# A change to a kernel

A Trainium2 kernel in raw Bass. Each change is traced through the code before it is run; then its result is given, and at the end why.

## The inputs

From the reference program:

~~~python
kernel_name = 'mk_sandwich_d1_jaxref_r4_0dc602'
_drawn_inputs = setup_inputs
def setup_inputs(seed: int=0):
    np.random.seed(seed)
    _w = jnp.asarray
    def _L0_attn_setup():
        import jax, jax.numpy as jnp
        import numpy as np
        D_MODEL = 256
        NUM_HEADS = 16
        D_K = D_MODEL // NUM_HEADS
        B, S = (4, 512)
        key = jax.random.key(seed)
        k1, k2, k3 = jax.random.split(key, 3)
        x = jax.random.normal(k1, (B, S, D_MODEL), dtype=jnp.float32)
        w_qkv = jax.random.normal(k2, (3, NUM_HEADS, D_K, D_MODEL), dtype=jnp.float32) / np.sqrt(D_MODEL)
        w_o = jax.random.normal(k3, (D_MODEL, D_MODEL), dtype=jnp.float32) / np.sqrt(D_MODEL)
        return {'x': x, 'w_qkv': w_qkv, 'w_o': w_o}
    _L0_attn_in = _L0_attn_setup()
    def _L0_ffn_setup():
        import jax, jax.numpy as jnp
        import numpy as np
        D_MODEL, D_FF, RANK = (256, 1024, 64)
        B, S = (4, 1024)
        key = jax.random.key(seed)
        ks = jax.random.split(key, 7)
        return {'x': jax.random.normal(ks[0], (B, S, D_MODEL), dtype=jnp.float32), 'U1': jax.random.normal(ks[1], (D_MODEL, RANK), dtype=jnp.float32) * 0.02, 'V1': jax.random.normal(ks[2], (RANK, D_FF), dtype=jnp.float32) * 0.02, 'b1': jnp.zeros((D_FF,), dtype=jnp.float32), 'U2': jax.random.normal(ks[3], (D_FF, RANK), dtype=jnp.float32) * 0.02, 'V2': jax.random.normal(ks[4], (RANK, D_MODEL), dtype=jnp.float32) * 0.02, 'b2': jnp.zeros((D_MODEL,), dtype=jnp.float32)}
    _L0_ffn_in = _L0_ffn_setup()
    _d = {'L0_attn_x': _L0_attn_in['x'], 'L0_attn_w_qkv': _L0_attn_in['w_qkv'], 'L0_attn_w_o': _L0_attn_in['w_o'], 'L0_ffn_U1': _L0_ffn_in['U1'], 'L0_ffn_V1': _L0_ffn_in['V1'], 'L0_ffn_b1': _L0_ffn_in['b1'], 'L0_ffn_U2': _L0_ffn_in['U2'], 'L0_ffn_V2': _L0_ffn_in['V2'], 'L0_ffn_b2': _L0_ffn_in['b2']}
    _x0 = _d['L0_attn_x']
    _d['L0_attn_x'] = jax.random.normal(jax.random.fold_in(jax.random.key(seed), 1), (8, 1024, 256), dtype=_x0.dtype)
    del _x0
    return _d
def setup_inputs(seed=0):
    import zlib
    import numpy as np
    out = dict(_drawn_inputs(seed))
    spreads = {'L0_ffn_b1': (0.0, 0.1), 'L0_ffn_b2': (0.0, 0.1)}
    factors = {'L0_ffn_U1': 3.59, 'L0_ffn_V1': 3.605}
    for name, (base, spread) in spreads.items():
        noise = np.random.default_rng([zlib.crc32(name.encode()), seed]).standard_normal(out[name].shape)
        drawn = base * np.exp(spread * noise) if base else spread * noise
        out[name] = jnp.asarray(drawn.astype(out[name].dtype))
    for name, factor in factors.items():
        out[name] = (out[name] * factor).astype(out[name].dtype)
    return out
~~~

## The kernel

This version passes the check below. Parts that the changes do not touch are left out, as marked.

~~~python
from contextlib import ExitStack
# ... lines 2 to 8 stand in the diff
P = 128
DK = 16
QUAD = 4
# ... lines 12 to 18 stand in the diff
    H = D // DK
    RANK = u1.shape[1]
    FF = v1.shape[1]
    NT = S // P
    NC = S // CH
    TC = CH // P
    KD = D // P
    NF = FF // P
    NQ = H // QUAD
    HT = P // DK
    VW = DK + 1
    STEPS = [(c, kt) for c in range(NC) for kt in range(TC * (c + 1))]
    NS = len(STEPS)
    TOTAL = NQ * NS
    def width(k):
        c, kt = STEPS[k]
        first = max(c * CH, kt * P)
        return first, (c + 1) * CH - first
    def diagonal(k):
        c, kt = STEPS[k]
        return kt >= TC * c
    def diagonals(s):
        return sum(diagonal(t % NS) for t in range(s))
    UNITS = [(i, j) for i in range(NT) for j in range(QUAD)]
    SPREAD = 9
    _cols = [width(k)[1] for k in range(SPREAD)]
    _all = sum(i + 1 for i, j in UNITS)
    UNITS_AT, _n, _done = [], 0, 0
    for k in range(SPREAD):
        goal = _all * sum(_cols[:k + 1]) / sum(_cols)
        here = []
        while _n < len(UNITS) and (_done < goal - 0.5 or k == SPREAD - 1):
            here.append(UNITS[_n])
            _done += UNITS[_n][0] + 1
            _n += 1
        UNITS_AT.append(here)
    UNITS_AT += [[] for _ in range(NS - SPREAD)]
    NU = len(UNITS)
    ctx = ExitStack()
    def sb(name, shape, dt=F32):
        return ctx.enter_context(nc.sbuf_tensor(name, shape, dt))
    sems = []
    def sem(name):
        s = ctx.enter_context(nc.semaphore(name))
        sems.append(s)
        return s
    with ctx:
        wqkv = sb("wqkv", [P, KD, 3 * D])
        wo = sb("wo", [P, KD, D])
        u1s = sb("u1s", [P, KD, RANK])
        v1s = sb("v1s", [RANK, FF])
        b1s = sb("b1s", [P, NF])
        u2s = sb("u2s", [P, NF, RANK])
        v2s = sb("v2s", [2 * RANK, D])
        b2s = sb("b2s", [P, D])
        ident = sb("ident", [P, P])
        mask = sb("mask", [P, S], BF16)
# ... lines 76 to 88 stand in the diff
        xres = sb("xres", [P, NT, D])
        y = sb("y", [P, NT, D])
        x2T = sb("x2T", [P, KD, CH])
        lowT = sb("lowT", [RANK, CH])
        hid = sb("hid", [P, NF, CH])
        attT = hid[:, :, :].rearrange("p f n -> p (f n)")[:, 0:KD * S].rearrange("p (k n) -> p k n", k=KD)
        backT = sb("backT", [2 * RANK, CH])
        bst = sb("bst", [P, 4, TC, 6])
        mv = sb("mv", [P, 4, TC, 2])
        rstd = sb("rstd", [P, 4, TC])
        ps_max = ctx.enter_context(nc.psum_tensor("ps_max", [P, 2, S], F32))
        ps_st = ctx.enter_context(nc.psum_tensor("ps_st", [P, 2, CH], F32))
        ps_pv = ctx.enter_context(nc.psum_tensor("ps_pv", [P, CH], F32))
        ps_side = ctx.enter_context(nc.psum_tensor("ps_side", [P, CH], F32))
        w_loaded = sem("w_loaded")
        consts_set = sem("consts_set")
        xin_loaded = [sem(f"xin_loaded{c}") for c in range(NC)]
        xres_loaded = sem("xres_loaded")
        max_full = sem("max_full")
        max_read = sem("max_read")
        st_full = sem("st_full")
        exp_done = sem("exp_done")
        masked = sem("masked")
        pv_done = sem("pv_done")
# ... lines 113 to 122 stand in the diff
        mrow_set = sem("mrow_set")
# ... lines 124 to 130 stand in the diff
            at = [[] for _ in range(TOTAL + 2)]
            at[0] += [("v", 0), ("v", 1)]
            at[3] += [("v", 2)]
            at[4] += [("v", 3)]
            for g in range(NQ):
                if g < NQ - 1 or nxt:
                    at[NS * g + SPREAD] += [("m", g)]
                at[NS * g + 6] += [("o", g, 0)]
                at[min(NS * (g + 1) + 1, TOTAL)] += [("o", g, 1)]
            if prev:
                at[1] += [("attT", 0, 0), ("attT", 0, 1)]
                at[2] += [("attT", 1, 0), ("attT", 1, 1)]
                for w in range(4):
                    at[4 + w] += [("wo", w)]
                slot = 12
                for c in range(NC):
                    for job in ffn(c):
                        at[slot] += [job]
                        slot += 1
            if nxt:
                for n, job in enumerate([("xT", c, kt) for c in range(NC) for kt in range(KD)]):
                    at[8 + n] += [job]
                for n, job in enumerate(way_in(0)):
                    at[12 + n] += [job]
                for n, job in enumerate(way_in(1)):
                    at[27 + 2 * n] += [job]
            return at
        def ffn(c):
            return ([("x2T", c, kt) for kt in range(KD)] + [("low", c)]
                    + [("hid", c, f) for f in range(NF)] + [("back", c), ("res", c, 0), ("res", c, 1)])
        def stats_at(prev, nxt):
            t = []
            if nxt:
                t += [(3, 0, 0), (5, 0, 1)]
            if prev:
                t += [(6, 1, 0), (8, 1, 1), (9, 2, 0), (10, 2, 1), (26, 3, 0), (40, 3, 1)]
            return sorted(t)
        def norms_at(prev, nxt):
            t = []
            if nxt:
                t += [(4, 0, 0), (6, 0, 1)]
            if prev:
                t += [(7, 1, 0), (8, 1, 1), (10, 2, 0), (11, 2, 1), (27, 3, 0), (41, 3, 1)]
            return sorted(t)
        def number(at):
            return {job: n for n, job in enumerate(j for jobs in at for j in jobs)}
        def block(b, prev, main, nxt, at, stats, norms, units_at):
            place = number(at)
            last = len(at)
            def m_jobs_before(n):
                return sum(1 for j in list(place)[:n] if j[0] == "m")
            def pe_program(pe):
                unit = 0
                def scores_for_max(g, i, j):
# ... lines 185 to 196 stand in the diff
                    g, k = divmod(s, NS)
                    c, kt = STEPS[k]
                    q0, n = width(k)
# ... lines 200 to 208 stand in the diff
                    q0, n = width(k)
                    pe.wait_ge(exp_done, QUAD * (s + 1))
                    if diagonal(k):
                        pe.wait_ge(masked, diagonals(s + 1))
                    if kt == 0 and NC * g + c >= 1:
                        pe.wait_ge(acc_read, NC * g + c)
                    if g == 0 and kt % 2 == 0:
                        pe.wait_ge(side_free, place[("v", kt // 2)] + 1)
                    for j in range(QUAD):
                        h = QUAD * g + j
                        mm = nc.tensor.matmul(ps_pv[32 * j:32 * j + 32, q0 - c * CH:q0 - c * CH + n],
                                              vaug[:, kt, h * VW:h * VW + 32], prob[:, s % RING, j, 0:n],
                                              start=(kt == 0), stop=(kt == TC * (c + 1) - 1))
                    mm.then_inc(pv_done, 1)
                def job(what, *a):
                    n = place[(what, *a)]
                    if n:
                        pe.wait_ge(side_free, n)
                    mm = None
                    if what in ("xT", "attT", "x2T"):
                        c, kt = a
                        if what == "attT":
# ... lines 231 to 237 stand in the diff
                    elif what == "qk":
                        tile, which, c = a
                        col = which * D + tile * P
                        for kt in range(KD):
                            mm = nc.tensor.matmul(ps_side[:, :], wqkv[:, kt, col:col + P],
                                                  xnT[:, kt, c * CH:(c + 1) * CH], start=(kt == 0), stop=(kt == KD - 1))
                    elif what in ("v", "wo"):
                        w, = a
                        src, wt, col = (xnT, wqkv, 2 * D) if what == "v" else (attT, wo, 0)
                        for t in range(2):
                            for kt in range(KD):
                                t0 = (2 * w + t) * P
                                mm = nc.tensor.matmul(ps_side[:, t * D:(t + 1) * D], src[:, kt, t0:t0 + P],
                                                      wt[:, kt, col:col + D], start=(kt == 0), stop=(kt == KD - 1))
                    elif what == "m":
                        pe.wait_ge(max_read, NU * (m_jobs_before(n) + 1))
                        mm = nc.tensor.transpose(ps_side[0:QUAD * NT, 0:P], rmax[:, :], ident[:, :])
                    elif what == "o":
                        g, c = a
                        pe.wait_ge(acc_read, NC * g + c + 1)
                        for t in range(TC):
                            mm = nc.tensor.transpose(ps_side[:, t * P:(t + 1) * P],
                                                     oacc[:, c, t * P:(t + 1) * P], ident[:, :])
                    elif what == "low":
                        c, = a
                        for kt in range(KD):
                            mm = nc.tensor.matmul(ps_side[0:RANK, :], u1s[:, kt, :], x2T[:, kt, :],
                                                  start=(kt == 0), stop=(kt == KD - 1))
                    elif what == "hid":
                        c, f = a
                        mm = nc.tensor.matmul(ps_side[:, :], v1s[:, f * P:(f + 1) * P], lowT[:, :], start=True, stop=True)
                    elif what == "back":
                        c, = a
                        pe.wait_ge(gelu_done, c + 1)
                        for f in range(NF):
                            r = RANK * (f % 2)
                            mm = nc.tensor.matmul(ps_side[r:r + RANK, :], u2s[:, f, :], hid[:, f, :],
                                                  start=(f < 2), stop=(f >= NF - 2))
                    elif what == "res":
                        c, w = a
                        for t in range(2):
                            t0 = (2 * w + t) * P
                            mm = nc.tensor.matmul(ps_side[:, t * D:(t + 1) * D], backT[:, t0:t0 + P], v2s[:, :],
                                                  start=True, stop=True)
                    mm.then_inc(side_full, 1)
                for s in range(last):
                    if main and s < TOTAL:
                        g, k = divmod(s, NS)
                        units = units_at[s]
                        g_next = (g + 1) % NQ
                        if k == 0 and units:
                            if g_next in (0, NQ - 1):
                                pe.wait_ge(stacked[g_next], 16 * STACK_DMAS)
                        if k == 0 and g >= 1:
                            pe.wait_ge(mrow_set, 16 * MROW_DMAS * g)
                        done = 0
                        for j in range(QUAD):
                            scores(s, j)
                            upto = len(units) * (j + 1) // QUAD
                            for i, jj in units[done:upto]:
# ... lines 298 to 301 left out
                    elif main and s == TOTAL:
                        times_v(TOTAL - 1)
                    elif not main:
                        if units_at[s]:
                            pe.wait_ge(stacked[0], 16 * STACK_DMAS)
                        for i, jj in units_at[s]:
                            scores_for_max(0, i, jj)
                    for j in at[s]:
                        job(*j)
            def act_program(act):
                highs = 0
                def exponentials(s):
                    g, k = divmod(s, NS)
                    _, n = width(k)
                    if s >= RING:
                        act.wait_ge(pv_done, s - RING + 1)
                    for j in range(QUAD):
                        u = QUAD * s + j
                        act.wait_ge(st_full, u + 1)
                        nc.scalar.activation(prob[:, s % RING, j, 0:n], ps_st[:, u % 2, 0:n], ACT.Exp,
                                             scale=float(DK) ** -0.5).then_inc(exp_done, 1)
                def outputs(s):
                    g, k = divmod(s, NS)
                    c, kt = STEPS[k]
                    if kt != TC * (c + 1) - 1:
                        return
                    act.wait_ge(pv_done, s + 1)
                    if g:
                        act.wait_ge(side_full, place[("o", g - 1, c)] + 1)
                    nc.scalar.activation(oacc[:, c, :], ps_pv[:, :], ACT.Copy).then_inc(acc_read, 1)
                def job(what, *a):
                    nonlocal highs
                    n = place[(what, *a)]
                    if what in ("o", "res"):
                        return
                    act.wait_ge(side_full, n + 1)
                    if what in ("xT", "attT", "x2T"):
                        c, kt = a
                        dst = {"xT": xnT, "attT": attT, "x2T": x2T}[what]
                        c0 = 0 if what == "x2T" else c * CH
# ... lines 342 to 349 stand in the diff
                    elif what == "v":
                        w, = a
                        nc.scalar.activation(
                            vaug[:, 2 * w:2 * w + 2, 0:H * VW].rearrange("p t (h e) -> p t h e", e=VW)[:, :, :, 0:DK],
                            ps_side[:, :].rearrange("p (t h e) -> p t h e", t=2, e=DK), ACT.Copy).then_inc(side_free, 1)
                    elif what == "wo":
                        w, = a
                        nc.scalar.activation(y[:, 2 * w:2 * w + 2, :].rearrange("p t d -> p (t d)"), ps_side[:, :],
                                             ACT.Copy).then_inc(side_free, 1)
                    elif what == "m":
                        before = m_jobs_before(n)
                        if before:
                            act.wait_ge(mrow_set, 16 * MROW_DMAS * before)
                        nc.scalar.activation(mrow[:, 0, :], ps_side[0:QUAD * NT, 0:P], ACT.Copy,
                                             scale=-1.0).then_inc(high_done, 1)
                        highs += 1
                    elif what == "low":
                        nc.scalar.activation(lowT[:, :], ps_side[0:RANK, :], ACT.Copy).then_inc(side_free, 1)
                    elif what == "hid":
                        c, f = a
                        nc.scalar.activation(hid[:, f, :], ps_side[:, :], ACT.Identity,
                                             bias=b1s[:, f:f + 1]).then_inc(side_free, 1)
                        if f == NF - 1:
                            act.wait_ge(side_free, n + 1)
                            flat = hid[:, :, :].rearrange("p f n -> p (f n)")
                            nc.scalar.activation(flat, flat, ACT.Gelu_apprx_tanh).then_inc(gelu_done, 1)
                    elif what == "back":
                        nc.scalar.activation(backT[:, :], ps_side[:, :], ACT.Copy).then_inc(side_free, 1)
                for s in range(last):
                    if main and s < TOTAL:
                        exponentials(s)
                        if s >= 1:
                            outputs(s - 1)
                    elif main and s == TOTAL:
                        outputs(TOTAL - 1)
                    for j in at[s]:
                        job(*j)
            def dve_program(dve):
# ... lines 388 to 393 stand in the diff
                    ins.then_inc(dve_step, 1)
                    return steps
                def maxima(i, j):
                    nonlocal unit
                    dve.wait_ge(max_full, unit + 1)
                    keys = (i + 1) * P
                    nc.vector.tensor_tensor_reduce(
                        out=ps_max[:, unit % 2, 0:keys], in0=ps_max[:, unit % 2, 0:keys], in1=mask[:, S - keys:S], scale=1.0,
                        scalar=NEG, op0=ALU.add, op1=ALU.max,
                        accum_out=rmax[:, j * NT + i:j * NT + i + 1]).then_inc(max_read, 1)
                    unit += 1
                def statistics(n, c):
                    if n == 0:
                        dve.wait_ge(xin_loaded[c], 16)
                        src = xin
                    elif n == 1:
# ... lines 410 to 422 stand in the diff
                    for t in range(TC):
                        ins = nc.vector.bn_aggr(mv[:, n, t, :], bst[:, n, t, :])
# ... lines 425 to 446 stand in the diff
                        tiles = ps_side[:, :].rearrange("p (t j e) -> p t j e", t=TC, e=32)
                        at_ = step(nc.vector.reciprocal(rden[:, :, :], tiles[:, :, :, DK]))
                        dve.wait_ge(dve_step, at_)
                        nc.vector.tensor_tensor(
                            att[:, TC * c:TC * (c + 1), g * QUAD * DK:(g + 1) * QUAD * DK]
                            .rearrange("p t (j e) -> p t j e", e=DK),
                            tiles[:, :, :, 0:DK], rden[:, :, :].unsqueeze(3).to_broadcast([P, TC, QUAD, DK]),
                            ALU.mult).then_inc(side_free, 1)
                    elif what == "res":
                        c, w = a
                        dve.wait_ge(side_full, n + 1)
                        t0 = TC * c + 2 * w
                        nc.vector.tensor_tensor(y[:, t0:t0 + 2, :], ps_side[:, :].rearrange("p (t d) -> p t d", t=2),
                                                b2s[:, :].unsqueeze(1).to_broadcast([P, 2, D]),
                                                ALU.add).then_inc(side_free, 1)
                for s in range(last):
                    if s < len(units_at):
                        for i, j in units_at[s]:
# ... lines 465 to 470 stand in the diff
            def pool_program(pool):
                steps = 0
                def step(ins):
                    nonlocal steps
                    steps += 1
                    ins.then_inc(pool_step, 1)
                    return steps
                def mask_diagonal(s):
                    pool.wait_ge(exp_done, QUAD * (s + 1))
# ... lines 480 to 535 stand in the diff
                      .then_inc(xres_loaded, 16)
                if nxt:
                    bn = b + 1
                    for c in range(NC):
                        sl = slice(TC * c, TC * (c + 1))
                        src = x_b[bn] if isinstance(bn, int) else x_b[bass.ds(bn, 1)][0]
# ... lines 542 to 565 stand in the diff
                if main:
                    sp.wait_ge(stacked[NQ - 1], 16 * STACK_DMAS)
                if nxt:
                    for g in range(NQ - 1):
                        sp.wait_ge(stacked[g], 16 * STACK_DMAS)
                if ms:
                    sp.wait_ge(mrow_set, 16 * MROW_DMAS * ms)
                if prev:
                    sp.wait_ge(stored, 16 * NC)
            for s_ in sems:
                nc.sync.sem_clear(s_)
            nc.all_engine_barrier()
            with nc.Block() as blk:
                blk.tensor(pe_program)
                blk.scalar(act_program)
# ... lines 581 to 587 stand in the diff
                loads = [(wqkv, w_qkv_t.rearrange("(k p) m -> p k m", p=P)), (wo, w_o_t.rearrange("(k p) m -> p k m", p=P)),
                         (u1s, u1.rearrange("(k p) r -> p k r", p=P)), (v1s, v1), (b1s, b1_t),
                         (u2s, u2.rearrange("(f p) r -> p f r", p=P)),
                         (v2s[0:RANK, :], v2), (v2s[RANK:2 * RANK, :], v2),
                         (b2s, b2.partition_broadcast(P)), (ident, ident_in)]
                for dst, src in loads:
                    sp.dma_start(dst[:], src).then_inc(w_loaded, 16)
                sp.wait_ge(w_loaded, 16 * len(loads))
# ... lines 596 to 604 stand in the diff
            def _(pool):
                nc.gpsimd.memset(mask[:, :], 0.0).then_inc(consts_set, 1)
                pool.wait_ge(consts_set, 1)
                tri = mask[:, S - P:S]
                nc.gpsimd.affine_select(out=tri, in_=tri, compare_op=ALU.is_ge, fill=NEG, base=0,
                                        pattern=[[-1, P]], channel_multiplier=1)
        at = [[("xT", c, kt) for c in range(NC) for kt in range(KD)], way_in(0), way_in(1), [], [("m", NQ - 1)]]
        units = [[], [], [], UNITS, []]
        block(-1, False, False, True, at, [(0, 0, 0), (0, 0, 1)], [(0, 0, 0), (0, 0, 1)], units)
        def full(b, prev, nxt):
            units_at = []
            for s in range(TOTAL):
                g, k = divmod(s, NS)
                units_at.append(UNITS_AT[k] if g < NQ - 1 or nxt else [])
            block(b, prev, True, nxt, schedule(prev, nxt), stats_at(prev, nxt), norms_at(prev, nxt), units_at)
        full(0, False, True)
        with nc.Fori(1, B - 1) as b:
            full(b, True, True)
        full(B - 1, True, False)
        at = [[("attT", c, kt) for c in range(NC) for kt in range(KD)] + [("wo", w) for w in range(4)]]
        at += [ffn(0), [], ffn(1), []]
        block(B, True, False, False, at,
              [(0, 1, 0), (0, 1, 1), (0, 2, 0), (0, 2, 1), (2, 3, 0), (4, 3, 1)],
              [(0, 1, 0), (0, 1, 1), (0, 2, 0), (0, 2, 1), (2, 3, 0), (4, 3, 1)], [[] for _ in at])
def kernel(L0_attn_x, L0_attn_w_qkv, L0_attn_w_o, L0_ffn_U1, L0_ffn_V1, L0_ffn_b1, L0_ffn_U2, L0_ffn_V2, L0_ffn_b2):
    import numpy as np
    from concourse import bacc
    from concourse.bass_utils import run_bass_kernel_spmd
    x = np.ascontiguousarray(L0_attn_x)
    d = x.shape[-1]
    arrays = {
        "x": x,
        "w_qkv_t": np.ascontiguousarray(np.asarray(L0_attn_w_qkv).reshape(3 * d, d).T),
        "w_o_t": np.ascontiguousarray(np.asarray(L0_attn_w_o).T),
        "u1": np.ascontiguousarray(L0_ffn_U1),
        "v1": np.ascontiguousarray(L0_ffn_V1),
        "b1_t": np.ascontiguousarray(np.asarray(L0_ffn_b1).reshape(-1, P).T),
        "u2": np.ascontiguousarray(L0_ffn_U2),
        "v2": np.ascontiguousarray(L0_ffn_V2),
        "b2": np.ascontiguousarray(L0_ffn_b2),
        "ident_in": np.eye(P, dtype=np.float32),
    }
    nc = bacc.Bacc("TRN2", target_bir_lowering=False, num_devices=1)
    args = [nc.dram_tensor(n + "_dram", list(a.shape), mybir.dt.from_np(a.dtype), kind="ExternalInput").ap()
            for n, a in arrays.items()]
    out = nc.dram_tensor("out_dram", list(x.shape), F32, kind="ExternalOutput").ap()
    build(nc, *args, out)
    return run_bass_kernel_spmd(nc, [{n + "_dram": a for n, a in arrays.items()}], core_ids=[0]).results[0]["out_dram"]
~~~

## The check

Each version is built for the chip and then run in the instruction-level simulator with its race detector on. The run must end, and the outputs must be finite and agree with the reference within bounds. A version can fail by a data race, a semaphore race, a deadlock, NaN or inf, wrong values, a read of memory that it has not written, or a refusal by the build. The simulator fills memory that was never written with NaN and refuses most reads of bytes that still belong to an earlier tile.

## Change 1, to the kernel above

~~~diff
--- before.py
+++ after.py
@@ -2,7 +2,6 @@
 import concourse.bass as bass
 from concourse import mybir
 F32 = mybir.dt.float32
-F32R = mybir.dt.float32r
 BF16 = mybir.dt.bfloat16
 ALU = mybir.AluOpType
 ACT = mybir.ActivationFunctionType
@@ -12,7 +11,9 @@
 CH = 512
 EPS = 1e-5
 NEG = -3.0e38
-STACK = 3 * DK
+Q_PARTS = ((0, 3), (0, 2), (0, 1))
+K_PARTS = ((0, 3), (1, 2), (2, 1))
+STACK = 6 * DK
 RING = 3
 def build(nc, x, w_qkv_t, w_o_t, u1, v1, b1_t, u2, v2, b2, ident_in, out):
     B, S, D = x.shape
@@ -76,13 +77,14 @@
         mhalf = sb("mhalf", [P, NT])
         xin = sb("xin", [P, NT, D])
         xnT = sb("xnT", [P, KD, S])
-        parts = sb("parts", [P, 2, 2, S], F32R)
-        qst = sb("qst", [P, NQ, 2, S], F32R)
-        kst = sb("kst", [P, NQ, 2, S], F32R)
+        parts = sb("parts", [P, 2, 3, S], BF16)
+        rest = sb("rest", [P, 2, CH])
+        qst = sb("qst", [P, NQ, QUAD, S], BF16)
+        kst = sb("kst", [P, NQ, QUAD, S], BF16)
         vaug = sb("vaug", [P, NT, H * VW + DK])
         prob = sb("prob", [P, RING, QUAD, CH])
         rmax = sb("rmax", [P, QUAD * NT])
-        mrow = sb("mrow", [QUAD * NT, 2, P], F32R)
+        mrow = sb("mrow", [QUAD * NT, 2, P], BF16)
         oacc = sb("oacc", [P, 2, CH])
         rden = sb("rden", [P, TC, QUAD])
         att = sb("att", [P, NT, D])
@@ -113,10 +115,14 @@
         acc_read = sem("acc_read")
         side_full = sem("side_full")
         side_free = sem("side_free")
+        split_done = sem("split_done")
+        spilled = [sem(f"spilled{n}") for n in range(4)]
         high_done = sem("high_done")
         gelu_done = sem("gelu_done")
         stats_done = [sem(f"stats_done{n}") for n in range(4)]
+        root_done = [sem(f"root_done{n}") for n in range(4)]
         norm_done = [sem(f"norm_done{n}") for n in range(4)]
+        added = {n: sem(f"added{n}") for n in (1, 3)}
         dve_step = sem("dve_step")
         pool_step = sem("pool_step")
         stacked = [sem(f"stacked{g}") for g in range(NQ)]
@@ -124,7 +130,8 @@
         stored = sem("stored")
         x_b = x.rearrange("b (t p) d -> b p t d", p=P)
         out_b = out.rearrange("b (t p) d -> b p t d", p=P)
-        STACK_DMAS = QUAD * 6
+        scratch = nc.dram_tensor("parts_scratch", [2, 2, P, 3, S], BF16, kind="Internal").ap()
+        STACK_DMAS = 12
         def way_in(tile, later=()):
             return [("qk", tile, which, c) for which in range(2) for c in range(NC)]
         def schedule(prev, nxt):
@@ -185,12 +192,11 @@
                     nonlocal unit
                     if unit >= 2:
                         pe.wait_ge(max_read, unit - 1)
-                    r, p = 64 * (j % 2), j // 2
                     keys = (i + 1) * P
                     for k0 in range(0, keys, CH):
                         k1 = min(k0 + CH, keys)
-                        mm = nc.tensor.matmul(ps_max[:, unit % 2, k0:k1], qst[r:r + STACK, g, p, i * P:(i + 1) * P],
-                                              kst[r:r + STACK, g, p, k0:k1], start=True, stop=True)
+                        mm = nc.tensor.matmul(ps_max[:, unit % 2, k0:k1], qst[0:STACK, g, j, i * P:(i + 1) * P],
+                                              kst[0:STACK, g, j, k0:k1], start=True, stop=True)
                     mm.then_inc(max_full, 1)
                     unit += 1
                 def scores(s, j):
@@ -200,9 +206,8 @@
                     u = QUAD * s + j
                     if u >= 2:
                         pe.wait_ge(exp_done, u - 1)
-                    r, p = 64 * (j % 2), j // 2
-                    nc.tensor.matmul(ps_st[:, u % 2, 0:n], kst[r:r + STACK + 2, g, p, kt * P:(kt + 1) * P],
-                                     qst[r:r + STACK + 2, g, p, q0:q0 + n], start=True, stop=True).then_inc(st_full, 1)
+                    nc.tensor.matmul(ps_st[:, u % 2, 0:n], kst[:, g, j, kt * P:(kt + 1) * P],
+                                     qst[:, g, j, q0:q0 + n], start=True, stop=True).then_inc(st_full, 1)
                 def times_v(s):
                     g, k = divmod(s, NS)
                     c, kt = STEPS[k]
@@ -231,7 +236,7 @@
                             src, t0 = att, TC * c
                         else:
                             src, t0 = (xin if what == "xT" else y), TC * c
-                            pe.wait_ge(norm_done[0 if what == "xT" else 2], c + 1)
+                            pe.wait_ge(norm_done[0 if what == "xT" else 2], TC * (c + 1))
                         for t in range(TC):
                             mm = nc.tensor.transpose(ps_side[:, t * P:(t + 1) * P],
                                                      src[:, t0 + t, kt * P:(kt + 1) * P], ident[:, :])
@@ -342,8 +347,8 @@
                         nc.scalar.activation(dst[:, kt, c0:c0 + CH], ps_side[:, :], ACT.Copy).then_inc(side_free, 1)
                     elif what == "qk":
                         tile, which, c = a
-                        if (which, c) == (0, 0) and (tile or main):
-                            act.wait_ge(stacked[1 if tile else NQ - 1], 16 * STACK_DMAS)
+                        if tile:
+                            act.wait_ge(spilled[which], 16)
                         nc.scalar.activation(parts[:, which, 0, c * CH:(c + 1) * CH], ps_side[:, :],
                                              ACT.Copy).then_inc(high_done, 1)
                         highs += 1
@@ -388,6 +393,7 @@
                 unit = 0
                 steps = 0
                 highs = 0
+                rests = 0
                 def step(ins):
                     nonlocal steps
                     steps += 1
@@ -410,13 +416,13 @@
                         dve.wait_ge(side_free, place[("wo", 2 * c + 1)] + 1)
                         src = y
                     elif n == 2:
-                        dve.wait_ge(norm_done[1], c + 1)
+                        dve.wait_ge(added[1], TC * (c + 1))
                         src = xres
                     else:
                         dve.wait_ge(side_free, place[("res", c, 1)] + 1)
                         src = y
                     if c:
-                        dve.wait_ge(norm_done[n], c)
+                        dve.wait_ge(norm_done[n], TC * c)
                     for t in range(TC):
                         at_ = step(nc.vector.bn_stats(bst[:, n, t, :], src[:, TC * c + t, :]))
                     dve.wait_ge(dve_step, at_)
@@ -425,22 +431,33 @@
                         if t < TC - 1:
                             step(ins)
                     ins.then_inc(stats_done[n], 1)
+                def normalise(n, c):
+                    dve.wait_ge(root_done[n], c + 1)
+                    src = {0: xin, 1: y, 2: xres, 3: y}[n]
+                    dst = xin if n == 0 else y
+                    for t in range(TC):
+                        tt = TC * c + t
+                        nc.vector.tensor_scalar(dst[:, tt, :], src[:, tt, :], mv[:, n, t, 0:1],
+                                                rstd[:, n, t:t + 1], ALU.subtract, ALU.mult).then_inc(norm_done[n], 1)
                 def job(what, *a):
-                    nonlocal highs
+                    nonlocal highs, rests
                     n = place[(what, *a)]
                     if what == "qk":
                         tile, which, c = a
                         highs += 1
                         dve.wait_ge(high_done, highs)
-                        nc.vector.tensor_tensor(parts[:, which, 1, c * CH:(c + 1) * CH], ps_side[:, :],
-                                                parts[:, which, 0, c * CH:(c + 1) * CH].bitcast(F32),
+                        rests += 1
+                        if rests > 2:
+                            dve.wait_ge(split_done, rests - 2)
+                        nc.vector.tensor_tensor(rest[:, (rests - 1) % 2, :], ps_side[:, :],
+                                                parts[:, which, 0, c * CH:(c + 1) * CH],
                                                 ALU.subtract).then_inc(side_free, 1)
                     elif what == "m":
                         highs += 1
                         dve.wait_ge(high_done, highs)
                         nc.vector.scalar_tensor_tensor(
                             out=mrow[:, 1, :], in0=ps_side[0:QUAD * NT, 0:P], scalar=-1.0,
-                            in1=mrow[:, 0, :].bitcast(F32), op0=ALU.mult, op1=ALU.subtract).then_inc(side_free, 1)
+                            in1=mrow[:, 0, :], op0=ALU.mult, op1=ALU.subtract).then_inc(side_free, 1)
                     elif what == "o":
                         g, c = a
                         dve.wait_ge(side_full, n + 1)
@@ -465,6 +482,9 @@
                             maxima(i, j)
                     for j in at[s]:
                         job(*j)
+                    for when, n, c in norms:
+                        if when == s:
+                            normalise(n, c)
                     for when, n, c in stats:
                         if when == s:
                             statistics(n, c)
@@ -480,56 +500,66 @@
                     tile = prob[:, s % RING, :, 0:P]
                     nc.gpsimd.affine_select(out=tile, in_=tile, compare_op=ALU.is_ge, fill=0.0, base=0,
                                             pattern=[[0, QUAD], [1, P]], channel_multiplier=-1).then_inc(masked, 1)
-                def normalise(n, c):
+                def inverse_root(n, c):
                     pool.wait_ge(stats_done[n], c + 1)
-                    var = mv[:, n, :, 1]
-                    k = step(nc.gpsimd.tensor_scalar(rstd[:, n, :], var, EPS, None, ALU.add))
+                    k = step(nc.gpsimd.tensor_scalar(rstd[:, n, :], mv[:, n, :, 1], EPS, None, ALU.add))
                     pool.wait_ge(pool_step, k)
-                    k = step(nc.gpsimd.tensor_tensor(out=rstd[:, n, :], in0=rstd[:, n, :], in1=mhalf[:, 0:TC], op=ALU.pow))
-                    pool.wait_ge(pool_step, k)
+                    nc.gpsimd.tensor_tensor(out=rstd[:, n, :], in0=rstd[:, n, :], in1=mhalf[:, 0:TC],
+                                            op=ALU.pow).then_inc(root_done[n], 1)
+                def add_residual(n, c):
                     if n == 1 and c == 0:
                         pool.wait_ge(xres_loaded, 16)
-                    if n == 3:
-                        pass
-                    for t in range(TC):
-                        tt = TC * c + t
-                        src = {0: xin, 1: y, 2: xres, 3: y}[n]
-                        dst = {0: xin, 1: y, 2: y, 3: y}[n]
-                        ins = nc.gpsimd.tensor_scalar(dst[:, tt, :], src[:, tt, :], mv[:, n, t, 0:1],
-                                                      rstd[:, n, t:t + 1], ALU.subtract, ALU.mult)
-                        if n in (0, 2):
-                            if t < TC - 1:
-                                step(ins)
-                        else:
-                            k = step(ins)
-                    if n in (1, 3):
-                        pool.wait_ge(pool_step, k)
-                        dst = xres if n == 1 else y
-                        sl = slice(TC * c, TC * (c + 1))
-                        ins = nc.gpsimd.tensor_tensor(out=dst[:, sl, :], in0=y[:, sl, :], in1=xres[:, sl, :], op=ALU.add)
-                    ins.then_inc(norm_done[n], 1)
+                    dst = xres if n == 1 else y
+                    for t in range(TC * c, TC * (c + 1)):
+                        pool.wait_ge(norm_done[n], t + 1)
+                        nc.gpsimd.tensor_tensor(out=dst[:, t, :], in0=y[:, t, :], in1=xres[:, t, :],
+                                                op=ALU.add).then_inc(added[n], 1)
+                splits = 0
+                def split(which, c, n):
+                    nonlocal splits
+                    pool.wait_ge(side_free, n + 1)
+                    src = rest[:, splits % 2, :]
+                    sl = slice(c * CH, (c + 1) * CH)
+                    k = step(nc.gpsimd.tensor_copy(parts[:, which, 1, sl], src))
+                    pool.wait_ge(pool_step, k)
+                    nc.gpsimd.tensor_tensor(out=parts[:, which, 2, sl], in0=src, in1=parts[:, which, 1, sl],
+                                            op=ALU.subtract).then_inc(split_done, 1)
+                    splits += 1
                 for s in range(last):
                     if main and s < TOTAL and diagonal(s % NS):
                         mask_diagonal(s)
+                    for j in at[s]:
+                        if j[0] == "qk":
+                            split(j[2], j[3], place[j])
+                    for when, n, c in stats:
+                        if when == s:
+                            inverse_root(n, c)
                     for when, n, c in norms:
-                        if when == s:
-                            normalise(n, c)
-            def stack(sp, g):
-                for j in range(QUAD):
-                    src0 = (QUAD * (g % 2) + j) * DK
-                    r, p = 64 * (j % 2), j // 2
-                    for dst, which, order in ((qst, 0, (0, 1, 0)), (kst, 1, (0, 0, 1))):
-                        for n, part in enumerate(order):
-                            sp.dma_start(dst[r + n * DK:r + (n + 1) * DK, g, p, :].bitcast(F32),
-                                         parts[src0:src0 + DK, which, part, :].bitcast(F32)).then_inc(stacked[g], 16)
-            def max_rows(sp, g, count):
+                        if when == s and n in (1, 3):
+                            add_residual(n, c)
+            def spill(sp, tile):
+                for which in range(2):
+                    n = place[("qk", tile, which, NC - 1)]
+                    sp.wait_ge(side_free, n + 1)
+                    sp.wait_ge(split_done, sum(1 for j in list(place)[:n + 1] if j[0] == "qk"))
+                    sp.dma_start(scratch[tile, which], parts[:, which, :, :]).then_inc(spilled[2 * tile + which], 16)
+            def stack(sp, g, waits=True):
+                tile, h0 = g // 2, QUAD * (g % 2)
+                for dst, which, runs in ((qst, 0, Q_PARTS), (kst, 1, K_PARTS)):
+                    if waits:
+                        sp.wait_ge(spilled[2 * tile + which], 16)
+                    row = 0
+                    for first, count in runs:
+                        rows = scratch[tile, which, h0 * DK:(h0 + QUAD) * DK].rearrange("(j p) a n -> a p j n", p=DK)
+                        for n in range(count):
+                            part = first + n if which == 0 else K_PARTS.index((first, count))
+                            sp.dma_start(dst[row:row + DK, g, :, :], rows[part]).then_inc(stacked[g], 16)
+                            row += DK
+            def max_rows(sp, g):
                 sp.wait_ge(side_free, place[("m", g)] + 1)
-                gn = (g + 1) % NQ
-                for j in range(QUAD):
-                    r, p = 64 * (j % 2) + STACK, j // 2
-                    for part in range(2):
-                        sp.dma_start(qst[r + part:r + part + 1, gn, p, :].bitcast(F32).rearrange("a (i q) -> a i q", q=P),
-                                     mrow[NT * j:NT * (j + 1), part, :].bitcast(F32)).then_inc(mrow_set, 16)
+                for part in range(2):
+                    row = qst[STACK + part:STACK + part + 1, (g + 1) % NQ, :, :]
+                    sp.dma_start(row.rearrange("a j (i q) -> a (j i) q", q=P), mrow[:, part, :]).then_inc(mrow_set, 16)
             def sp_program(sp):
                 if prev:
                     sp.dma_start(xres[:, :, :], x_b[bass.ds(b - 1, 1)][0] if not isinstance(b, int) else x_b[b - 1])\
@@ -542,24 +572,32 @@
                         sp.dma_start(xin[:, sl, :], src[:, sl, :]).then_inc(xin_loaded[c], 16)
                 ms = 0
                 if main:
-                    stack(sp, NQ - 1)
+                    stack(sp, NQ - 1, waits=False)
                     for g in range(NQ):
+                        if nxt and g == 1:
+                            spill(sp, 0)
+                            stack(sp, 0)
                         if g < NQ - 1 or nxt:
-                            max_rows(sp, g, ms)
+                            max_rows(sp, g)
                             ms += 1
-                        if nxt and g < NQ - 1:
-                            sp.wait_ge(side_free, place[("qk", g // 2, 1, NC - 1)] + 1)
+                        if nxt and g == 1:
                             sp.wait_ge(st_full, QUAD * NS * (g + 1))
-                            stack(sp, g)
+                            stack(sp, 1)
+                        if nxt and g == 2:
+                            spill(sp, 1)
+                            sp.wait_ge(st_full, QUAD * NS * (g + 1))
+                            stack(sp, 2)
                 elif nxt:
-                    for g in range(NQ - 1):
-                        sp.wait_ge(side_free, place[("qk", g // 2, 1, NC - 1)] + 1)
-                        stack(sp, g)
-                    max_rows(sp, NQ - 1, ms)
+                    for tile in range(2):
+                        spill(sp, tile)
+                        stack(sp, 2 * tile)
+                        if tile == 0:
+                            stack(sp, 1)
+                    max_rows(sp, NQ - 1)
                     ms += 1
                 if prev:
                     for c in range(NC):
-                        sp.wait_ge(norm_done[3], c + 1)
+                        sp.wait_ge(added[3], TC * (c + 1))
                         sl = slice(TC * c, TC * (c + 1))
                         dst = out_b[b - 1] if isinstance(b, int) else out_b[bass.ds(b - 1, 1)][0]
                         sp.dma_start(dst[:, sl, :], y[:, sl, :]).then_inc(stored, 16)
@@ -581,7 +619,7 @@
                 blk.vector(dve_program)
                 blk.gpsimd(pool_program)
                 blk.sync(sp_program)
-        MROW_DMAS = 2 * QUAD
+        MROW_DMAS = 2
         with nc.Block() as blk:
             @blk.sync
             def _(sp):
@@ -596,9 +634,10 @@
             @blk.vector
             def _(dve):
                 nc.vector.memset(mhalf[:, :], -0.5)
-                for r in (32, 96):
-                    nc.vector.memset(kst[r:r + 32, :, :, :].bitcast(F32), 1.0)
-                    nc.vector.memset(qst[r:r + 32, :, :, :].bitcast(F32), 0.0)
+                nc.vector.memset(qst[STACK:P, :, :, :], 0.0)
+                nc.vector.memset(kst[STACK:P, :, :, :], 0.0).then_inc(dve_step, 1)
+                dve.wait_ge(dve_step, 1)
+                nc.vector.memset(kst[STACK:STACK + 2, :, :, :], 1.0)
                 nc.vector.memset(vaug[:, :, H * VW:], 0.0)
                 nc.vector.memset(vaug[:, :, 0:H * VW].rearrange("p t (h e) -> p t h e", e=VW)[:, :, :, DK], 1.0)
             @blk.gpsimd
~~~

### Trace

1. The hunks in order.
- Constants: F32R goes; `Q_PARTS`, `K_PARTS` arrive; STACK becomes 96.
- Buffers: `parts` [P,2,3,S] BF16, `rest` [P,2,CH] F32, `qst`/`kst` [P,NQ,QUAD,S] BF16, `mrow` BF16.
- Semaphores: `split_done`, `spilled[4]`, `root_done[4]`, `added[1]`, `added[3]`.
- DRAM `parts_scratch`; STACK_DMAS = 12.
- PE: max matmuls use partitions 0:96, score matmuls all 128; transposes wait for `norm_done` at TC*(c+1).
- ACT: the qk copy waits for `spilled[which]` on tile 1.
- DVE: statistics waits change; `normalise` moves here from Pool; qk residue goes to `rest`; the main loop gains a norms pass.
- Pool: `inverse_root`, `add_residual`, `split`.
- SP: `spill`, a new `stack`, `max_rows` with two DMAs, reordered main sequence.
- Setup: MROW_DMAS = 2 and new memsets.

2. Space per partition. `parts` goes from 2*2*1024*4 = 16384 to 2*3*1024*2 = 12288 bytes, and `rest` adds 4096. `qst` stays at 32768 (4*2*1024*4 against 4*4*1024*2), and so does `kst`. `mrow` shrinks from 1024 to 512. The total does not grow.

3. Do the six blocks pair properly? For q the runs (0,3), (0,2), (0,1) give parts 0,1,2,0,1,0. For k, `K_PARTS.index((first, count))` gives 0,0,0,1,1,2. These are the six leading products, in 6*16 = 96 rows. `rows[part]` is [16,4,1024], equal to `dst[row:row + DK, g, :, :]`. Six DMAs for each of q and k make 12, which matches STACK_DMAS.

4. Rows 96 to 127. `kst[STACK:P]` is set to 0 and increments `dve_step`; the wait at 1 orders the later write of 1.0 into rows 96 and 97. `qst` is 0 there until `max_rows` writes rows 96 and 97. Rows 98 to 127 are zero on both sides, so the 128-row score matmul reads only written bytes. The destination `a (j i) q` is 1 x 32 x 128, and `mrow[:, part, :]` holds rows j*NT+i in the same order. The m split into two bf16 parts leaves a small error, common to all keys of a query, so it cancels in the division by the denominator.

5. Scratch and `parts` reuse. NS = 4 + 8 = 12. `stack(0)` comes after `spill(0)`, which waits for the qk job at slot 15. PE issues that after all scores of group 0 (s < 12), and the Trainium skill's TensorE page says matmuls complete in program order, so the old `qst` group 0 is free. `stack(1)` waits for `st_full` 96 and `stack(2)` for 144. The opening read of scratch[1] by `stack(3)` precedes `spill(1)`: PE waits for `stacked[3]` at s = 24, then m(2) at slot 33 leads through `side_free` to `max_rows(2)`, which stands before `spill(1)`. Tile 1 writes to `parts` are held by `act.wait_ge(spilled[which], 16)`. All four `spilled` values are reached before a block ends, by the waits in `stack(0)` and `stack(2)`. No race appears here.

6. `rest` has two slots. The DVE waits for `split_done` at rests-2 before the third write. Pool reads slot `splits % 2` after `side_free` n+1, and increments `split_done` on the subtraction. The copy that reads the same slot comes earlier and is waited on by `pool_step`. The slot order agrees.

7. The normalisation now crosses engines twice: statistics on DVE increments `stats_done[n]`, `inverse_root` on Pool waits for `stats_done[n]` at c+1 and increments `root_done[n]`, and `normalise` on DVE waits for `root_done[n]` at c+1. What is the DVE order within one slot s? The printed loop has the maxima and the jobs first, then
`for when, n, c in norms: if when == s: normalise(n, c)`
and only then
`for when, n, c in stats: if when == s: statistics(n, c)`.
So an entry with the same slot in both lists places the consumer before its producer on one in-order engine.

8. Do such entries occur? The first block is called as `block(-1, False, False, True, at, [(0, 0, 0), (0, 0, 1)], [(0, 0, 0), (0, 0, 1)], units)`. The signature order is at, stats, norms, units_at, so both lists hold (0,0,0) at slot 0, and the diff does not touch the call. At s = 0, `units_at[0]` is empty and the xT jobs have no DVE branch in the printed code. The first DVE action is therefore `normalise(0, 0)`, with `dve.wait_ge(root_done[0], 1)` while `root_done[0]` = 0 after the clears.

9. Can anything else raise `root_done[0]`? Its only increment is in `inverse_root`. Pool at s = 0 has no qk job and begins with `inverse_root(0, 0)`, whose first line is `pool.wait_ge(stats_done[0], 1)`. `stats_done[0]` is incremented only in `statistics`, at `ins.then_inc(stats_done[n], 1)`, and that stands behind the blocked DVE wait. DVE waits on Pool and Pool waits on DVE. PE stops too, at `pe.wait_ge(norm_done[0], 4)` for the first xT transpose; ACT waits for `side_full` 1, and SP in `spill(0)` waits for `side_free`. The cycle is closed on every schedule. Before the change Pool ran the whole normalisation and DVE did not wait for it in this slot.

10. The same pattern recurs. `stats_at` has (8,1,1) and `norms_at` has (8,1,1) in full blocks with `prev`. There DVE would wait for `root_done[1]` at 2 before computing chunk 1. The final block repeats (0,1,0), (0,1,1), (2,3,0) and others in both lists. The remaining full-block pairs, such as (3,0,0) with (4,0,0), are a slot apart and would be fine.

11. Could the build refuse first? Both operands of each score and max matmul are bf16 with fp32 PSUM output. The DMAs copy bf16 to bf16, so none casts. Pool touches only SBUF (`rest`, `parts`, `rstd`, `mv`, `mhalf`, `y`, `xres`, `prob`, `mask`). The memsets start at partition 96. DVE's `rest` subtraction takes one PSUM tensor and one SBUF tensor. No printed operand breaks a stated rule.

12. Weighing. Nothing ahead of slot 0 of the first block looks wrong, since setup orders its two overlapping `kst` memsets. The certain fault is the cycle between `normalise(0, 0)` on DVE and `inverse_root(0, 0)` on Pool, met before any matmul runs. The forecast is a hang.

Verdict before the run: it deadlocks (chance of passing: 3 in 100).

### Result

The version deadlocked.

~~~text
DeadlockException: Deadlock detected!
simulate(): machine quiescent with 45 timeline(s) still parked — deadlock:
  core 0 I-151: parked on SemWait { wait: SyncWait { sync_type: semaphore, id: 129, ant_name: Some("norm_done0"), wait_mode: sem_ge_imm, wait_value: Some(4), wait_reg: None }, receive_overhead_ns: 29 }
  core 0 I-282: parked on SemWait { wait: SyncWait { sync_type: semaphore, id: 112, ant_name: Some("side_full"), wait_mode: sem_ge_imm, wait_value: Some(1), wait_reg: None }, receive_overhead_ns: 8 }
[cut]
~~~

## Trying a fix

Steps 7 to 9 found this. The message's norm_done0 at 4 is PE's first xT wait; side_full at 1 is ACT's. A plain swap strands statistics(0, 1); Pool's final-block order blocks statistics(2, 0) too. Both engines need merging by phase and chunk.

~~~diff
--- before.py
+++ after.py
@@ -483,10 +483,7 @@
                     for j in at[s]:
                         job(*j)
-                    for when, n, c in norms:
+                    for when, n, c, norm in sorted([(*t, 0) for t in stats] + [(*t, 1) for t in norms]):
                         if when == s:
-                            normalise(n, c)
-                    for when, n, c in stats:
-                        if when == s:
-                            statistics(n, c)
+                            (normalise if norm else statistics)(n, c)
             def pool_program(pool):
                 steps = 0
@@ -532,9 +529,8 @@
                         if j[0] == "qk":
                             split(j[2], j[3], place[j])
-                    for when, n, c in stats:
-                        if when == s:
+                    for when, n, c, norm in sorted([(*t, 0) for t in stats] + [(*t, 1) for t in norms]):
+                        if when == s and not norm:
                             inverse_root(n, c)
-                    for when, n, c in norms:
-                        if when == s and n in (1, 3):
+                        elif when == s and n in (1, 3):
                             add_residual(n, c)
             def spill(sp, tile):
~~~

Each chunk now runs statistics, root, normalisation and residual before its successor. Slot 8 computes statistics(1, 1) first, while slot 10 still normalises (2, 0) before statistics(2, 1). In the final block added[1] reaches 4 before statistics(2, 0) needs it. No count or buffer changes. The remaining risk is a fault in the scratch, stacking or bf16 code hidden by the early hang; the recount finds none, so a pass is likely. Chance of passing: 86 in 100.

The patched version passed the check.

The run confirms that the merged orders on DVE and Pool let every block end with correct values; the patched version was not run on a chip. It cures the fault and keeps all of change 1. DVE still waits for Pool's root of one chunk before the statistics of the next chunk of a phase, as the shared `mv` and `rstd` require. The order stated before the run is each engine's own: `statistics(1, 1)` waits for `norm_done[1]`, not for the residual of chunk 0, which Pool may still be adding. The Pool hunk was not tested alone. No other printed place needs mending.

## Why change 1 failed

An in-order engine cannot pass a wait whose increment depends on its own later instruction; this follows from the code's order. In the original kernel the same lists were safe because each normalisation on Pool needed only statistics that DVE had already issued, and so could raise the count that DVE's next statistics waited for. The Trainium skill's TensorE page calls the VectorE queue strict FIFO, so a chip would hang too (not run).

The trace in hindsight. Steps 7 to 9 decided it.

Step 9 is false in "DVE did not wait for it in this slot": the old `statistics(0, 1)` had `dve.wait_ge(norm_done[n], c)`, so DVE waited in slot 0 for Pool's `norm_done[0]` at 1. It was satisfiable because Pool needed only `stats_done[0]` at 1, already issued.

The trace also missed what that wait, now at 4 and raised by DVE itself, demands of any repair that keeps it: `normalise(0, 0)` must stand before `statistics(0, 1)`. It missed a second cycle as well. In slot 0 of the final block Pool reaches `inverse_root(2, 0)`, which needs `statistics(2, 0)`, before `add_residual(1, 0)`, whose `added[1]` those statistics wait for. The collisions named in step 10 are real by the code but were not reached in the first run. That run did not settle steps 3 to 6 either, since it stopped first; the patched version keeps the lists and the code of those steps, and it passed.

To carry over. When a producer and consumer that met across two engines are moved onto one in-order engine, check in every schedule list, edge blocks included, that the producer comes first on that engine, within a slot as well as between slots, and check each wait left in the producer that the moved consumer must now satisfy. Check the other engine's order too: none of its waits may need an increment that depends on its own later work.
